# A change to a kernel

A Trainium2 kernel in Tile. Each change is traced through the code before it is run; then its result is given, and at the end why.

## The inputs

The reference program's inputs, by name, type and shape:

~~~text
x: float32 [32, 64, 256]
cond_1024: float32 [32, 256]
L0_cond_Wx: float32 [256, 1024]
L0_cond_Wh: float32 [256, 1024]
L0_cond_b: float32 [1024]
L0_ffn_k0: bool [512, 1024]
L0_ffn_k1: bool [1024, 1024]
L0_ffn_k2: bool [1024, 256]
L0_ffn_s0: float32 []
L0_ffn_s1: float32 []
L0_ffn_s2: float32 []
~~~

## The kernel

This version passes the check below.

~~~python
from collections import deque
from contextlib import ExitStack
import concourse.bass as bass
import concourse.tile as tile
from concourse import mybir
from concourse.bass import ts
from concourse._compat import with_exitstack
F32 = mybir.dt.float32
F32R = mybir.dt.float32r
U8 = mybir.dt.uint8
AF = mybir.ActivationFunctionType
ALU = mybir.AluOpType
PSUM = bass.MemoryType.PSUM
@with_exitstack
def lstm_ffn(ctx: ExitStack, tc: tile.TileContext, x, cond, wx_d, wh_d, b_d, k0_d, k1_d, k2_d, s0_d, s1_d, s2_d, out):
    nc = tc.nc
    P = 128
    N, T, D = x.shape
    H = cond.shape[1]
    G = 4 * H
    NQ = 4
    HQ = H // NQ
    F0 = k0_d.shape[1]
    F1 = k1_d.shape[1]
    FC0, FC1 = F0 // P, F1 // P
    SB = 16
    NB = T // SB
    TB = SB * N
    SH = 4
    AHEAD = 12
    X_STEPS = 21
    FIRST_CHORE = 2
    W2_STEP = 24
    WARM_UP = 8
    SUM_STEP = 28
    const = ctx.enter_context(tc.tile_pool(name="const", bufs=1))
    wpool = ctx.enter_context(tc.tile_pool(name="wx", bufs=1))
    xpool = ctx.enter_context(tc.tile_pool(name="x", bufs=4))
    gpool = ctx.enter_context(tc.tile_pool(name="xg", bufs=28))
    apool = ctx.enter_context(tc.tile_pool(name="act", bufs=24))
    hpool = ctx.enter_context(tc.tile_pool(name="hist", bufs=2))
    cell = ctx.enter_context(tc.tile_pool(name="cell", bufs=2))
    upool = ctx.enter_context(tc.tile_pool(name="bits", bufs=4))
    ps_g = ctx.enter_context(tc.tile_pool(name="ps_g", bufs=1, space=PSUM))
    ps_f = ctx.enter_context(tc.tile_pool(name="ps_f", bufs=4, space=PSUM))
    ps_o = ctx.enter_context(tc.tile_pool(name="ps_o", bufs=2, space=PSUM))
    ctx.enter_context(tc.manual_schedule())
    def act(shape, dtype, name):
        return apool.tile(shape, dtype, tag="act", name=name)
    xq = {}
    def load_x(i, half, engines, part=slice(0, SB // 2)):
        if part.start == 0:
            xq[i, half] = xpool.tile([P, SB // 2, HQ], F32, tag="x", name=f"x{i}_{half}")
        t0 = i * SB + half * (SB // 2)
        for q in range(NQ):
            engines[q % len(engines)].dma_start(
                out=xq[i, half][q * N : (q + 1) * N, part],
                in_=x[:, t0 + part.start : t0 + part.stop, ts(q, HQ)],
            )
    bias_tile = const.tile([P, 352], F32, name="bias")
    bias = bias_tile[:, : 4 * HQ].rearrange("p (g j) -> p g j", g=4)
    wh = const.tile([P, 2, G], F32, name="wh")
    wx = wpool.tile([P, 2, G], F32, tag="wx", name="wx")
    w0 = const.tile([P, 2, F0], F32R, name="w0")
    w1 = const.tile([P, FC0, F1], F32R, name="w1")
    w2 = const.tile([P, 2, FC1, P], F32R, name="w2")
    warm = const.tile([P, 40], F32, name="warm")
    nc.vector.memset(warm, 0.0)
    idle = const.tile([P, 512], mybir.dt.bfloat16, name="idle")
    nc.vector.memset(idle, 0.0)
    first = warm[:, 4 : 4 + N]
    nc.vector.memset(first[:1], 1.0)
    b_row = [act([P, 2, H], F32, f"b_row{i}") for i in range(2)]
    for t in b_row:
        nc.vector.memset(t, 0.0)
    def load_gates(t, w_d, pair, engines, chunks=slice(0, 2)):
        w_rows = w_d.rearrange("(p b) g -> p b g", b=2)
        cols = ts(pair, 2 * H)
        if len(engines) == 1:
            halves = [slice(0, P)]
        else:
            halves = [slice(0, P // 2), slice(P // 2, P)]
        for engine, half in zip(engines, halves):
            engine.dma_start(out=t[half, chunks, cols], in_=w_rows[half, chunks, cols])
    both = [nc.sync, nc.scalar]
    load_x(0, 0, both)
    for k in range(2):
        for pair, engine in enumerate(both):
            load_gates(wx, wx_d, pair, [engine], slice(k, k + 1))
    load_x(0, 1, both)
    for pair in range(2):
        load_gates(wh, wh_d, pair, both)
    nc.scalar.activation(warm[:, 1:2], warm[:, :1], AF.Sigmoid)
    h_first = const.tile([P, HQ], F32, name="h_first")
    nc.gpsimd.dma_start(out=h_first, in_=cond.rearrange("n (q j) -> q n j", q=NQ))
    b_rows = b_d.rearrange("(o g h) -> o g h", o=1, g=4)
    for i in range(2):
        nc.gpsimd.dma_start(out=b_row[i][:1], in_=b_rows[:, ts(i, 2)])
    scales = []
    for i, s_d in enumerate((s0_d, s1_d, s2_d)):
        s = const.tile([P, 1], F32, name=f"s{i}")
        nc.gpsimd.dma_start(out=s, in_=s_d.partition_broadcast(P))
        scales.append(s)
    load_x(1, 0, [nc.sync])
    load_x(1, 1, [nc.sync])
    k0_rows = k0_d.rearrange("(s p b) g -> s p b g", s=2, b=2)
    k0_bits = []
    for i in range(2):
        t = act([P, 2, F0], U8, f"k0_{i}")
        nc.sync.dma_start(out=t, in_=k0_rows[i])
        k0_bits.append(t)
    sgn2, nsgn2, nsgn = [], [], []
    for i, s in enumerate(scales[:2]):
        g2 = const.tile([P, 1], F32, name=f"sgn2_{i}")
        nc.gpsimd.tensor_scalar(g2, s, 0.0, 4.0, ALU.is_ge, ALU.mult)
        nc.gpsimd.tensor_scalar(g2, g2, -2.0, 0.0, ALU.add, ALU.add)
        gn2 = const.tile([P, 1], F32, name=f"nsgn2_{i}")
        nc.gpsimd.tensor_scalar(gn2, g2, -1.0, 0.0, ALU.mult, ALU.add)
        gn = const.tile([P, 1], F32, name=f"nsgn_{i}")
        nc.gpsimd.tensor_scalar(gn, g2, -0.5, 0.0, ALU.mult, ALU.add)
        sgn2.append(g2)
        nsgn2.append(gn2)
        nsgn.append(gn)
    total = const.tile([P, 1], F32, name="total")
    nc.gpsimd.tensor_tensor(total, scales[0], sgn2[0], ALU.mult)
    nc.gpsimd.tensor_tensor(total, total, scales[1], ALU.mult)
    nc.gpsimd.tensor_tensor(total, total, sgn2[1], ALU.mult)
    nc.gpsimd.tensor_tensor(total, total, scales[2], ALU.mult)
    minus1 = const.tile([P, 1], F32, name="minus1")
    nc.gpsimd.memset(minus1, -1.0)
    k1_rows = k1_d.rearrange("(k p) f -> k p f", p=P)
    k2_rows = k2_d.rearrange("(k p) f -> p k f", p=P)
    bits = {}
    def load_bits(i):
        if i >= FC0 + 2:
            return
        t = bits[i] = upool.tile([P, 1024], U8, tag="bits", name=f"bits{i}")
        if i < FC0:
            nc.sync.dma_start(out=t, in_=k1_rows[i])
        else:
            nc.sync.dma_start(out=t.rearrange("p (k f) -> p k f", k=4), in_=k2_rows[:, ts(i - FC0, 4), :])
    def make_w0(k, half):
        cols = ts(half, F0 // 2)
        tmp = act([P, F0 // 2], F32, f"w0t{k}{half}")
        nc.scalar.activation(tmp, k0_bits[0][:, k, cols], AF.Identity, scale=sgn2[0])
        return lambda: nc.vector.scalar_tensor_tensor(
            w0[:, k, cols], k0_bits[1][:, k, cols], nsgn2[0], tmp, ALU.mult, ALU.add
        )
    def make_w1(k):
        nc.scalar.activation(w1[:, k, :], bits[k], AF.Identity, bias=nsgn[1], scale=sgn2[1])
        load_bits(4 + k)
    def make_w2(k, m):
        nc.scalar.activation(
            w2[:, m, ts(k, 4)].rearrange("p k (q j) -> p k q j", q=NQ),
            bits[FC0 + k].rearrange("p (k q m j) -> p m k q j", k=4, q=NQ, m=2)[:, m],
            AF.Identity,
            bias=minus1,
            scale=2.0,
        )
    xT = {}
    def turn_x(i, half, part=slice(0, SB // 2)):
        if part.start == 0:
            xT[i, half] = act([P, SB // 2, 2, N], F32, f"xT{i}_{half}")
        nc.vector.transpose(
            xT[i, half][:, part], xq[i, half][:, part].rearrange("p t (j b) -> p t b j", b=2)
        )
    wx_q = wx.rearrange("p k (g q j) -> p k q g j", g=4, q=NQ)
    wh_q = wh.rearrange("p k (g q j) -> p k q g j", g=4, q=NQ)
    xg = {}
    load = [0]
    left_over = [2]
    turns = deque()
    def x_part(p, t, k, slots, start):
        i, s = divmod(t, SB // 2)
        for q in range(NQ):
            nc.tensor.matmul(
                p[q * N : (q + 1) * N, t % 2, slots],
                xT[i // 2, i % 2][:, s, k, :],
                wx_q[:, k, q, slots],
                start=start,
                stop=False,
                skip_group_check=True,
            )
    def x_bank(t):
        return ps_f.tile([P, 2, 4, HQ], F32, tag="pf", name=f"px{t}")
    def evict_x(p, t):
        xg[t] = gpool.tile([P, 2, 4 * HQ], F32, tag="xg", name=f"xg{t}")
        b = bias.rearrange("p g j -> p (g j)").unsqueeze(1).to_broadcast([P, 2, 4 * HQ])
        load[0] += 1
        nc.vector.tensor_tensor(xg[t], p.rearrange("p t g j -> p t (g j)"), b, ALU.add)
    def next_x(half):
        if half < 2 * NB:
            load[0] += 1
            turn_x(*divmod(half, 2))
            if half + 4 < 2 * NB:
                load_x(*divmod(half + 4, 2), [nc.sync])
    def x_products(t0, t1):
        for t in range(t0, t1, 2):
            p = x_bank(t)
            for s in range(2):
                for k in range(2):
                    start = s == 0 and k == 0
                    passes = min(left_over[0], 2)
                    if passes == 1:
                        x_part(p, t + s, k, slice(0, 2), start)
                        yield 1
                        x_part(p, t + s, k, slice(2, 4), False)
                    else:
                        x_part(p, t + s, k, slice(0, 4), start)
                    if s == 1 and k == 1:
                        evict_x(p, t)
                        half, left = divmod(t + 2, SB // 2)
                        if left == 2 and half + 1 < 2 * NB:
                            turns.append(half + 1)
                        if left == 6 and turns:
                            next_x(turns.popleft())
                    yield passes
    hist, hparts = {}, {}
    gate_banks = [ps_g.tile([P, TB], F32, tag=f"gates{i}", name=f"gates{i}") for i in range(2)]
    gates = [g[:, : 2 * HQ].rearrange("p (g j) -> p g j", j=HQ) for g in gate_banks]
    def gates_from_h(t, hT):
        for i, g in enumerate(gates):
            for k in range(2):
                for q in range(NQ):
                    nc.tensor.matmul(
                        g[q * N : (q + 1) * N],
                        hT[:, k, :],
                        wh_q[:, k, q, ts(i, 2)],
                        start=False,
                        stop=(k == 1),
                        skip_group_check=True,
                    )
    def gates_from_x(t):
        x_t = xg[t // 2 * 2][:, t % 2].rearrange("p (g j) -> p g j", g=4)
        for i, g in enumerate(gates):
            nc.scalar.copy(g, x_t[:, ts(i, 2)])
    def cell_step(t, c):
        sig = cell.tile([P, 3, HQ], F32, tag="sig", name=f"sig{t}")
        cand = cell.tile([P, HQ], F32, tag="cand", name=f"cand{t}")
        nc.scalar.activation(sig[:, 0:2, :], gates[0], AF.Sigmoid)
        nc.scalar.activation(cand, gates[1][:, 1], AF.Tanh)
        nc.scalar.activation(sig[:, 2, :], gates[1][:, 0], AF.Sigmoid)
        kept = cell.tile([P, HQ], F32, tag="kept", name=f"kept{t}")
        nc.vector.tensor_mul(kept, sig[:, 1, :], c)
        new = cell.tile([P, HQ], F32, tag="new", name=f"new{t}")
        nc.vector.tensor_mul(new, sig[:, 0, :], cand)
        c = cell.tile([P, HQ], F32, tag="c", name=f"c{t}")
        nc.vector.tensor_add(c, kept, new)
        th = cell.tile([P, HQ], F32, tag="th", name=f"th{t}")
        nc.scalar.activation(th, c, AF.Tanh)
        h = cell.tile([P, HQ], F32, tag="h", name=f"h{t}")
        nc.vector.tensor_mul(h, sig[:, 2, :], th)
        i, s = divmod(t, SH)
        if s == 0:
            hist[i] = hpool.tile([P, 2, SH * N], F32, tag="hist", name=f"hist{i}")
        hT = hist[i][:, :, ts(s, N)]
        nc.vector.transpose(hT, h.rearrange("p (j b) -> p b j", b=2))
        if t + 1 < T:
            gates_from_x(t + 1)
        return c, hT
    def split_h(i):
        b, s = divmod(i, SB // SH)
        if s == 0:
            hparts[b] = (
                hpool.tile([P, 2, TB], F32R, tag="hhi", name=f"hhi{b}"),
                hpool.tile([P, 2, TB], F32R, tag="hlo", name=f"hlo{b}"),
            )
        hi, lo = (p[:, :, ts(s, SH * N)] for p in hparts[b])
        full = hist.pop(i)
        nc.scalar.copy(hi, full)
        nc.vector.tensor_tensor(lo, full, hi, ALU.subtract)
    def evict(p, name):
        hi, lo = (act([P, TB], F32R, f"{name}{s}") for s in "hl")
        load[0] += 1
        nc.scalar.activation(hi, p, AF.Relu)
        nc.vector.scalar_tensor_tensor(lo, p, 0.0, hi, ALU.max, ALU.subtract)
        return hi, lo
    def output(b, po):
        for half in range(2):
            o = act([P, SB // 2, 2, 32], F32, f"o{b}_{half}")
            for m in range(2):
                turn_out(o, po[m][:, ts(half, TB // 2)], m)
                yield
            o = o.rearrange("p t m j -> p t (m j)")
            scale_out(o, xq[b, half])
            store(b, half, o, [nc.sync])
            yield
    def store(b, half, o, engines):
        t0 = b * SB + half * (SB // 2)
        for q in range(NQ):
            engines[q % len(engines)].dma_start(
                out=out[:, t0 : t0 + SB // 2, ts(q, HQ)], in_=o[q * N : (q + 1) * N]
            )
    def turn_out(o, p, m):
        nc.vector.transpose(o[:, :, m, :], p.rearrange("p (t n) -> p t n", n=N))
    def scale_out(o, res):
        nc.vector.scalar_tensor_tensor(o, o, total, res, ALU.mult, ALU.add)
    K2, F2, CB = FC0 // 2, F1 // 2, TB // 2
    sums = {}
    def make_sum(s, k):
        a11, a21 = w1[:, k, :F2], w1[:, k, F2:]
        a12, a22 = w1[:, K2 + k, :F2], w1[:, K2 + k, F2:]
        if s == 4:
            if k == 0:
                sums[s] = wpool.tile([P, K2, F2], F32R, tag="wx", name="s4")
            t = sums[s][:, k]
        else:
            t = gpool.tile([P, F2], F32R, tag="xg", name=f"s{s}_{k}")
        in0, in1, op = {
            1: (a21, a22, ALU.add),
            2: (sums.get((1, k)), a11, ALU.subtract),
            3: (a11, a21, ALU.subtract),
            4: (a12, sums.get((2, k)), ALU.subtract),
        }[s]
        nc.vector.tensor_tensor(t, in0, in1, op)
        sums[s, k] = t
    def parts(pool, tag, name):
        return [pool.tile([P, 2, CB], F32R, tag=tag, name=f"{name}{s}") for s in "hl"]
    def last_block(b):
        hi, lo = hparts.pop(b)
        full, b11, b2, t, a1 = [], {}, {}, {}, {}
        t2 = hpool.tile([P, K2, CB], F32, tag="hlo", name="t2")
        u = hpool.tile([P, 2, 2, CB], F32, tag="hhi", name="u")
        def quarter(i, k):
            return {1: full[k][:, 0], 2: t2[:, k], 3: full[k][:, 1], 4: full[K2 + k][:, 0]}[i]
        def differ(i, k):
            in0, in1 = {
                1: (full[k][:, 1], full[k][:, 0]),
                2: (full[K2 + k][:, 1], full[k][:, 0]),
                3: (full[K2 + k][:, 1], full[k][:, 1]),
                4: (full[K2 + k][:, 0], t2[:, k]),
            }[i]
            nc.vector.tensor_tensor(quarter(i, k), in0, in1, ALU.subtract)
        def split(i, k):
            if k % 2 == 0:
                t[i, k // 2] = parts(gpool, "xg", f"t{i}_{k}")
            h, l = (a[:, k % 2] for a in t[i, k // 2])
            nc.scalar.copy(h, quarter(i, k))
            nc.vector.tensor_tensor(l, quarter(i, k), h, ALU.subtract)
        def side(i):
            return lambda k, n: t[i, k // 2][n][:, k % 2]
        def product(bank, pair, a, b, first, last):
            for i in range(2):
                for k in range(K2):
                    for n in range(2):
                        nc.tensor.matmul(
                            bank[pair][:, i],
                            a(k)[:, ts(2 * pair + i, P)],
                            b(k, n),
                            start=first and i == 0 and k == 0 and n == 0,
                            stop=last and k == K2 - 1 and n == 1,
                            skip_group_check=True,
                        )
        def bank(name):
            return [ps_f.tile([P, 2, CB], F32, tag="pf", name=f"{name}{pair}") for pair in range(2)]
        def take(rows, half, pair, p):
            h, l = parts(apool, "act", f"c{rows}{half}_{pair}")
            nc.scalar.activation(h, p, AF.Relu)
            nc.vector.scalar_tensor_tensor(l, p, 0.0, h, ALU.max, ALU.subtract)
            for i in range(2):
                a1[rows * K2 + 2 * pair + i, half] = h[:, i], l[:, i]
        def take_sum(rows, half, pair, p, c):
            nc.vector.tensor_tensor(c, p, c, ALU.add)
            take(rows, half, pair, c)
        for m in range(FC0):
            p = ps_f.tile([P, TB], F32, tag="pf", name=f"p0_{b}_{m}")
            for n, (k, a) in enumerate(((0, hi), (0, lo), (1, hi), (1, lo))):
                nc.tensor.matmul(p, w0[:, k, ts(m, P)], a[:, k, :], start=(n == 0), stop=(n == 3))
            f = act([P, 2, CB], F32, f"f_{m}")
            full.append(f)
            nc.scalar.activation(f.rearrange("p c n -> p (c n)"), p, AF.Relu)
            if m < K2:
                if m % 2 == 0:
                    b11[m // 2] = parts(apool, "act", f"b11_{m}")
                h, l = (t[:, m % 2] for t in b11[m // 2])
                f = f[:, 0]
            else:
                b2[m - K2] = h, l = parts(apool, "act", f"b2_{m}")
            nc.scalar.copy(h, f)
            nc.vector.tensor_tensor(l, f, h, ALU.subtract)
            if m > K2:
                for i in (1, 2):
                    differ(i, m - K2 - 1)
            yield
        for half in range(2):
            load_x(b, half, [nc.sync])
        for i in (1, 2):
            differ(i, K2 - 1)
        x = bank("x")
        q = [g.rearrange("p (i n) -> p i n", i=2) for g in gate_banks]
        for pair in range(2):
            product(x, pair, lambda k: w1[:, k, :F2], lambda k, n: b11[k // 2][n][:, k % 2], True, False)
            nc.scalar.copy(q[pair], x[pair])
            for k in range(2):
                split(2, 2 * pair + k)
        for pair in range(2):
            product(x, pair, lambda k: w1[:, K2 + k, :F2], lambda k, n: b2[k][n][:, 0], False, True)
        for k in range(K2):
            split(1, k)
        for pair in range(2):
            take(0, 0, pair, x[pair])
        for pair in range(2):
            product(q, pair, lambda k: sums[2, k], side(2), False, False)
        nc.scalar.copy(u[:, 0], q[0])
        for i in (3, 4):
            for k in range(K2):
                differ(i, k)
            for k in range(K2):
                split(i, k)
            if i == 3:
                nc.scalar.copy(u[:, 1], q[1])
        v = [act([P, 2, CB], F32, f"v{pair}") for pair in range(2)]
        for pair in range(2):
            product(q, pair, lambda k: sums[1, k], side(1), False, False)
            nc.scalar.copy(v[pair], q[pair])
        r = bank("r")
        for pair in range(2):
            product(r, pair, lambda k: sums[3, k], side(3), True, False)
        for pair in range(2):
            take_sum(1, 1, pair, r[pair], v[pair])
        for pair in range(2):
            product(r, pair, lambda k: w1[:, K2 + k, F2:], side(4), False, True)
            take_sum(1, 0, pair, r[pair], u[:, pair])
        for pair in range(2):
            product(q, pair, lambda k: sums[4, k], lambda k, n: b2[k][n][:, 1], False, True)
            take(0, 1, pair, q[pair])
        po = [ps_o.tile([P, TB], F32, tag="po", name=f"po{b}_{m}") for m in range(2)]
        po_half = {
            (0, 0): po[0][:, :CB],
            (0, 1): po[0][:, CB:],
            (1, 0): po[1][:, :CB],
            (1, 1): ps_f.tile([P, TB], F32, tag="pf", name=f"po{b}_2")[:, :CB],
        }
        def layer2(half, m, ks, first, last):
            for k in ks:
                for n in range(2):
                    nc.tensor.matmul(
                        po_half[half, m],
                        w2[:, m, k],
                        a1[k, half][n],
                        start=first and k == ks[0] and n == 0 and (half, m) != (0, 1),
                        stop=last and k == ks[-1] and n == 1,
                        skip_group_check=True,
                    )
        os = [act([P, SB // 2, 2, 32], F32, f"o{b}_{half}") for half in range(2)]
        for ks in (range(K2), range(K2, FC0)):
            for m in range(2):
                layer2(0, m, ks, ks[0] == 0, ks[0] > 0)
        for m in range(2):
            turn_out(os[0], po_half[0, m], m)
        o = os[0].rearrange("p t m j -> p t (m j)")
        scale_out(o, xq[b, 0])
        store(b, 0, o, [nc.sync, nc.scalar])
        for m in range(2):
            layer2(1, m, [*range(K2, FC0), *range(K2)], True, True)
            turn_out(os[1], po_half[1, m], m)
            scale_out(os[1][:, :, m, :], xq[b, 1][:, :, ts(m, 32)])
        store(b, 1, os[1].rearrange("p t m j -> p t (m j)"), [nc.sync, nc.scalar])
    def ffn_block(b):
        hi, lo = hparts.pop(b)
        a0 = []
        for m in range(FC0):
            p = ps_f.tile([P, TB], F32, tag="pf", name=f"p0_{b}_{m}")
            for n, (k, a) in enumerate(((0, hi), (0, lo), (1, hi), (1, lo))):
                nc.tensor.matmul(p, w0[:, k, ts(m, P)], a[:, k, :], start=(n == 0), stop=(n == 3))
                if n < 3:
                    yield 1
            a0.append(evict(p, f"a0_{b}_{m}"))
            yield 1
        for half in range(2):
            load_x(b, half, [nc.sync])
        po = [ps_o.tile([P, TB], F32, tag="po", name=f"po{b}_{m}") for m in range(2)]
        a1 = {}
        def layer2(pairs):
            for m, k in pairs:
                for n in range(2):
                    nc.tensor.matmul(
                        po[m], w2[:, m, k], a1[k][n], start=(k == 0 and n == 0), stop=(k == FC1 - 1 and n == 1)
                    )
                    yield 1
        p1 = {}
        order = [(m, k) for ks in (range(0, 6), range(6, FC0)) for m in (0, 1) for k in ks]
        order += [(m, k) for m in range(2, FC1) for k in range(FC0)]
        for m, k in order:
            if k == 0:
                p1[m] = ps_f.tile([P, TB], F32, tag="pf", name=f"p1_{b}_{m}")
            for n in range(2):
                nc.tensor.matmul(
                    p1[m],
                    w1[:, k, ts(m, P)],
                    a0[k][n],
                    start=(k == 0 and n == 0),
                    stop=(k == FC0 - 1 and n == 1),
                )
                if not (k == FC0 - 1 and n == 1):
                    yield 1
            if k == FC0 - 1:
                a1[m] = evict(p1.pop(m), f"a1_{b}_{m}")
                yield 1
                if m >= 2 and m < FC1 - 1:
                    yield from layer2([(0, m - 2), (1, m - 2)])
        last = FC1 - 1
        yield from layer2([(0, last - 2), (0, last - 1), (1, last - 2)])
        yield from layer2([(0, last), (1, last - 1), (1, last)])
        outputs.append(output(b, po))
    outputs = deque()
    p_idle = ps_f.tile([P, TB], F32, tag="pf", name="p_idle")
    for g in gate_banks:
        nc.tensor.matmul(g, idle[:, :P], idle, start=True, stop=True)
    for n in range(WARM_UP):
        nc.tensor.matmul(p_idle, idle[:, :P], idle, start=True, stop=True)
    turn_x(0, 0, slice(0, SB // 4))
    turn_x(0, 0, slice(SB // 4, SB // 2))
    for i in range(4):
        load_bits(i)
    for half in range(2):
        load_x(2, half, [nc.sync])
    hT = const.tile([P, 2, N], F32, name="hT_first")
    c = cell.tile([P, HQ], F32, tag="c", name="c_first")
    nc.vector.memset(c, 0.0)
    def copy_bias():
        p_bias = ps_o.tile([P, 4, HQ], F32, tag="po", name="p_bias")
        for q in range(NQ):
            for i, t in enumerate(b_row):
                nc.tensor.matmul(
                    p_bias[q * N : (q + 1) * N, 2 * i : 2 * i + 2],
                    first,
                    t.rearrange("p g (q j) -> p q g j", q=NQ)[:, q],
                    start=(i == 0),
                    stop=True,
                    skip_group_check=True,
                )
        nc.vector.tensor_copy(bias, p_bias)
    banks = [x_bank(t) for t in range(0, SB // 2, 2)]
    for slots in (slice(0, 2), slice(2, 4)):
        for t in range(SB // 2):
            x_part(banks[t // 2], t, 0, slots, t % 2 == 0 and slots.start == 0)
    copy_bias()
    for t in range(SB // 2):
        x_part(banks[t // 2], t, 1, slice(0, 4), False)
        if t % 2:
            evict_x(banks[t // 2], t - 1)
            if t == 1:
                turn_x(0, 1)
    nc.vector.transpose(hT, h_first.rearrange("p (j b) -> p b j", b=2))
    for _ in x_products(SB // 2, AHEAD):
        pass
    gates_from_x(0)
    def ffn():
        for b in range(NB - 1):
            yield from ffn_block(b)
        yield from last_block(NB - 1)
    chores = deque()
    chores += [lambda k=k, h=h: make_w0(k, h) for k in range(2) for h in range(2)]
    chores += [lambda k=k: make_w1(k) for k in range(FC0)]
    chores2 = deque(lambda k=k, m=m: make_w2(k, m) for k in range(2) for m in range(2))
    sum_parts = deque(lambda s=s, k=k: make_sum(s, k) for k in range(K2) for s in range(1, 5))
    splits, w0_parts = deque(), deque()
    work = x_products(AHEAD, T)
    total_x = (T - AHEAD) * 4
    total_ffn = (NB - 1) * (4 * FC0 + 2 * FC0 * FC1 + 4 * FC1)
    done = 0
    for t in range(T):
        load[0] = 0
        gates_from_h(t, hT)
        c, hT = cell_step(t, c)
        if t % SH == SH - 1:
            splits.append(t // SH)
        if outputs:
            load[0] += 1
            if next(outputs[0], "end") == "end":
                outputs.popleft()
        if t == X_STEPS:
            work, done = ffn(), 0
        goal = (t + 1) * total_x // X_STEPS if t < X_STEPS else (t + 1 - X_STEPS) * total_ffn // (T - X_STEPS)
        while done < goal:
            left_over[0] = goal - done
            done += next(work)
        if t == X_STEPS - 1:
            next(work, None)
        if turns and load[0] < 2:
            next_x(turns.popleft())
        if splits and (load[0] < 2 or t >= X_STEPS or t == SH * splits[0] + 2 * SH - 1):
            split_h(splits.popleft())
        else:
            if t >= FIRST_CHORE and chores:
                part = chores.popleft()()
                if part is not None:
                    w0_parts.append(part)
            elif t >= W2_STEP and chores2:
                chores2.popleft()()
            if w0_parts and (load[0] < 2 or t == X_STEPS - 1):
                w0_parts.popleft()()
            if sum_parts and t >= SUM_STEP and load[0] < 2:
                sum_parts.popleft()()
    assert not sum_parts
    for _ in work:
        if outputs and next(outputs[0], "end") == "end":
            outputs.popleft()
_INS = [
    "x", "cond_1024", "L0_cond_Wx", "L0_cond_Wh", "L0_cond_b",
    "L0_ffn_k0", "L0_ffn_k1", "L0_ffn_k2", "L0_ffn_s0", "L0_ffn_s1", "L0_ffn_s2",
]
def kernel(**inputs):
    import numpy as _np
    import concourse.bacc as _bacc
    import concourse.tile as _tile
    from concourse import mybir as _mybir
    from concourse.bass_utils import run_bass_kernel_spmd as _run
    nc = _bacc.Bacc("TRN2", target_bir_lowering=False, num_devices=1)
    arrays, args = {}, []
    for name in _INS:
        a = _np.ascontiguousarray(inputs[name])
        arrays[f"in_{name}_dram"] = a
        args.append(nc.dram_tensor(f"in_{name}_dram", a.shape, _mybir.dt.from_np(a.dtype), kind="ExternalInput").ap())
    x = inputs["x"]
    args.append(nc.dram_tensor("out_dram", x.shape, _mybir.dt.float32, kind="ExternalOutput").ap())
    with _tile.TileContext(nc) as tc:
        lstm_ffn(tc, *args)
    r = _run(nc, [arrays], core_ids=[0])
    return r.results[0]["out_dram"]
~~~

## The check

Each version is built for the chip and then run in the instruction-level simulator with its race detector on. The run must end, and the outputs must be finite and agree with the reference within bounds. A version can fail by a data race, a semaphore race, a deadlock, NaN or inf, wrong values, a read of memory that it has not written, or a refusal by the build. The simulator fills memory that was never written with NaN and refuses most reads of bytes that still belong to an earlier tile. Tile gives a tile its slot at its first write; tiles of one tag take their slots in the order in which the code first writes them, while other ready work may be reordered; a deadlock over slots is found when the kernel is built.

## Change 1, to the kernel above

~~~diff
--- before.py
+++ after.py
@@ -28,10 +28,15 @@
     TB = SB * N
     SH = 4
     AHEAD = 12
-    X_STEPS = 21
+    X_STEPS = 20
+    FIRST_QUARTERS = 5
+    QUARTERS = [
+        [(5, 1), (5, 7)], [(5, 2), (5, 6)], [(5, 5), (6, 1)], [(5, 3), (5, 4)], [(6, 7), (6, 6)], [(6, 2), (6, 5)],
+        [(7, 1), (6, 3)], [(6, 4), (7, 7)], [(7, 6), (7, 2)], [(7, 5)], [(7, 3), (7, 4)],
+    ]
     FIRST_CHORE = 2
     W2_STEP = 24
-    WARM_UP = 8
+    WARM_UP = 6
     SUM_STEP = 28
     const = ctx.enter_context(tc.tile_pool(name="const", bufs=1))
     wpool = ctx.enter_context(tc.tile_pool(name="wx", bufs=1))
@@ -146,9 +151,11 @@
         return lambda: nc.vector.scalar_tensor_tensor(
             w0[:, k, cols], k0_bits[1][:, k, cols], nsgn2[0], tmp, ALU.mult, ALU.add
         )
-    def make_w1(k):
-        nc.scalar.activation(w1[:, k, :], bits[k], AF.Identity, bias=nsgn[1], scale=sgn2[1])
-        load_bits(4 + k)
+    def make_w1(k, half):
+        cols = ts(half, F1 // 2)
+        nc.scalar.activation(w1[:, k, cols], bits[k][:, cols], AF.Identity, bias=nsgn[1], scale=sgn2[1])
+        if half:
+            load_bits(4 + k)
     def make_w2(k, m):
         nc.scalar.activation(
             w2[:, m, ts(k, 4)].rearrange("p k (q j) -> p k q j", q=NQ),
@@ -168,6 +175,7 @@
     wh_q = wh.rearrange("p k (g q j) -> p k q g j", g=4, q=NQ)
     xg = {}
     load = [0]
+    copies = [0]
     left_over = [2]
     turns = deque()
     def x_part(p, t, k, slots, start):
@@ -192,6 +200,8 @@
         if half < 2 * NB:
             load[0] += 1
             turn_x(*divmod(half, 2))
+            if half >= FIRST_QUARTERS:
+                differences.extend((half, ns) for ns in ((1, 3), (2, 4)))
             if half + 4 < 2 * NB:
                 load_x(*divmod(half + 4, 2), [nc.sync])
     def x_products(t0, t1):
@@ -210,11 +220,95 @@
                     if s == 1 and k == 1:
                         evict_x(p, t)
                         half, left = divmod(t + 2, SB // 2)
-                        if left == 2 and half + 1 < 2 * NB:
+                        if left == 2 and half + 1 < FIRST_QUARTERS:
                             turns.append(half + 1)
                         if left == 6 and turns:
                             next_x(turns.popleft())
                     yield passes
+    wx_sum, x_sum, xq_banks, xg_quarter, uv = {}, {}, {}, {}, {}
+    differences = deque()
+    def sum_wx():
+        a11, a12 = wx[:, 0, : 2 * H], wx[:, 1, : 2 * H]
+        a21, a22 = wx[:, 0, 2 * H :], wx[:, 1, 2 * H :]
+        for i in (1, 2, 3, 4):
+            t = wx_sum[i] = act([P, 2 * H], F32, f"sx{i}")
+            in0, in1, op = {
+                1: (a21, a22, ALU.add),
+                2: (wx_sum[1], a11, ALU.subtract),
+                3: (a11, a21, ALU.subtract),
+                4: (a12, wx_sum.get(2), ALU.subtract),
+            }[i]
+            nc.gpsimd.tensor_tensor(t, in0, in1, op)
+    def x_quarter(i, k, half):
+        return xT[i // 2, i % 2][:, ts(half, SB // 4), k]
+    def differ_x(i, ns):
+        if i not in x_sum:
+            x_sum[i] = act([P, 4, SB // 4, N], F32, f"tx{i}")
+        t = x_sum[i]
+        b11, b12, b21, b22 = (x_quarter(i, k, half) for k in range(2) for half in range(2))
+        load[0] += 1
+        for n in ns:
+            in0, in1 = {1: (b12, b11), 2: (b22, t[:, 0]), 3: (b22, b12), 4: (b21, t[:, 1])}[n]
+            nc.vector.tensor_tensor(t[:, n - 1], in0, in1, ALU.subtract)
+    def quarter_bank(pool, tag, name):
+        return pool.tile([P, SB // 4, 2, HQ], F32, tag=tag, name=name)
+    def bias_of(pair):
+        b = bias[:, ts(pair, 2)].rearrange("p g j -> p (g j)")
+        return b.unsqueeze(1).to_broadcast([P, SB // 4, 2 * HQ])
+    def flat(p):
+        return p.rearrange("p t g j -> p t (g j)")
+    def take_x(i, pair, half, p, other):
+        t = xg_quarter[i, pair, half] = gpool.tile([P, SB // 4, 2, HQ], F32, tag="xg", name=f"xq{i}_{pair}{half}")
+        load[0] += 1
+        nc.vector.tensor_tensor(flat(t), flat(p), other, ALU.add)
+    def x_products_of(i, n):
+        banks = xq_banks.setdefault(i, {})
+        pair_of = {1: 0, 2: 0, 3: None, 4: 1, 5: None, 6: None, 7: None}
+        x, q, r = (banks.get(s) for s in "xqr")
+        if n == 1:
+            x = banks["x"] = quarter_bank(ps_f, "pf", f"qx{i}")
+            turns.append(i + 1)
+        if n == 7:
+            r = banks["r"] = quarter_bank(ps_f, "pf", f"qr{i}")
+            copies[0] += 1
+            nc.scalar.copy(flat(r), bias_of(1))
+        weights = {
+            1: (wx[:, 0], 0), 2: (wx[:, 1], 0), 4: (wx[:, 1], 2 * H),
+            3: (wx_sum[4], 0), 5: (wx_sum[1], 0), 6: (wx_sum[2], 0), 7: (wx_sum[3], 0),
+        }[n]
+        w = weights[0][:, weights[1] : weights[1] + 2 * H].rearrange("p (g q j) -> p q g j", g=2, q=NQ)
+        if n in (1, 2, 3):
+            b = {1: (0, 0), 2: (1, 0), 3: (1, 1)}[n]
+            b = x_quarter(i, *b)
+        else:
+            b = x_sum[i][:, {5: 0, 6: 1, 7: 2, 4: 3}[n]]
+        p = {1: x, 2: x, 7: r, 4: r}.get(n, q)
+        for s in range(SB // 4):
+            for k in range(NQ):
+                nc.tensor.matmul(
+                    p[k * N : (k + 1) * N, s],
+                    b[:, s],
+                    w[:, k],
+                    start=(n == 1 and s == 0),
+                    stop=(n in (2, 3, 4)),
+                    skip_group_check=True,
+                )
+        if n == 1:
+            q = banks["q"] = quarter_bank(ps_o, "po", f"qq{i}")
+            copies[0] += 1
+            nc.scalar.copy(q, x)
+        elif n == 2:
+            take_x(i, 0, 0, x, bias_of(0))
+        elif n in (6, 5):
+            t = uv[i, n] = act([P, SB // 4, 2, HQ], F32, f"uv{i}_{n}")
+            copies[0] += 1
+            nc.scalar.copy(t, q)
+            if n == 5:
+                take_x(i, 1, 1, r, flat(t))
+        elif n == 3:
+            take_x(i, 0, 1, q, bias_of(0))
+        elif n == 4:
+            take_x(i, 1, 0, r, flat(uv[i, 6]))
     hist, hparts = {}, {}
     gate_banks = [ps_g.tile([P, TB], F32, tag=f"gates{i}", name=f"gates{i}") for i in range(2)]
     gates = [g[:, : 2 * HQ].rearrange("p (g j) -> p g j", j=HQ) for g in gate_banks]
@@ -231,9 +325,13 @@
                         skip_group_check=True,
                     )
     def gates_from_x(t):
-        x_t = xg[t // 2 * 2][:, t % 2].rearrange("p (g j) -> p g j", g=4)
+        half, s = divmod(t, SB // 2)
         for i, g in enumerate(gates):
-            nc.scalar.copy(g, x_t[:, ts(i, 2)])
+            if half < FIRST_QUARTERS:
+                x_t = xg[t // 2 * 2][:, t % 2].rearrange("p (g j) -> p g j", g=4)[:, ts(i, 2)]
+            else:
+                x_t = xg_quarter[half, i, s // (SB // 4)][:, s % (SB // 4)]
+            nc.scalar.copy(g, x_t)
     def cell_step(t, c):
         sig = cell.tile([P, 3, HQ], F32, tag="sig", name=f"sig{t}")
         cand = cell.tile([P, HQ], F32, tag="cand", name=f"cand{t}")
@@ -507,6 +605,9 @@
     p_idle = ps_f.tile([P, TB], F32, tag="pf", name="p_idle")
     for g in gate_banks:
         nc.tensor.matmul(g, idle[:, :P], idle, start=True, stop=True)
+    zeros = [ps_o.tile([P, TB], F32, tag="po", name=f"zeros{i}") for i in range(2)]
+    for z in zeros:
+        nc.tensor.matmul(z, idle[:, :P], idle, start=True, stop=True)
     for n in range(WARM_UP):
         nc.tensor.matmul(p_idle, idle[:, :P], idle, start=True, stop=True)
     turn_x(0, 0, slice(0, SB // 4))
@@ -519,14 +620,14 @@
     c = cell.tile([P, HQ], F32, tag="c", name="c_first")
     nc.vector.memset(c, 0.0)
     def copy_bias():
-        p_bias = ps_o.tile([P, 4, HQ], F32, tag="po", name="p_bias")
+        p_bias = zeros[0][:, : 4 * HQ].rearrange("p (g j) -> p g j", g=4)
         for q in range(NQ):
             for i, t in enumerate(b_row):
                 nc.tensor.matmul(
                     p_bias[q * N : (q + 1) * N, 2 * i : 2 * i + 2],
                     first,
                     t.rearrange("p g (q j) -> p q g j", q=NQ)[:, q],
-                    start=(i == 0),
+                    start=False,
                     stop=True,
                     skip_group_check=True,
                 )
@@ -536,6 +637,7 @@
         for t in range(SB // 2):
             x_part(banks[t // 2], t, 0, slots, t % 2 == 0 and slots.start == 0)
     copy_bias()
+    sum_wx()
     for t in range(SB // 2):
         x_part(banks[t // 2], t, 1, slice(0, 4), False)
         if t % 2:
@@ -552,16 +654,17 @@
         yield from last_block(NB - 1)
     chores = deque()
     chores += [lambda k=k, h=h: make_w0(k, h) for k in range(2) for h in range(2)]
-    chores += [lambda k=k: make_w1(k) for k in range(FC0)]
+    chores += [lambda k=k, h=h: make_w1(k, h) for k in range(FC0) for h in range(2)]
     chores2 = deque(lambda k=k, m=m: make_w2(k, m) for k in range(2) for m in range(2))
     sum_parts = deque(lambda s=s, k=k: make_sum(s, k) for k in range(K2) for s in range(1, 5))
     splits, w0_parts = deque(), deque()
-    work = x_products(AHEAD, T)
-    total_x = (T - AHEAD) * 4
+    t_quarters = FIRST_QUARTERS * SB // 2
+    work = x_products(AHEAD, t_quarters)
+    total_x = (t_quarters - AHEAD) * 4 + sum(4 * len(row) for row in QUARTERS)
     total_ffn = (NB - 1) * (4 * FC0 + 2 * FC0 * FC1 + 4 * FC1)
     done = 0
     for t in range(T):
-        load[0] = 0
+        load[0] = copies[0] = 0
         gates_from_h(t, hT)
         c, hT = cell_step(t, c)
         if t % SH == SH - 1:
@@ -573,26 +676,42 @@
         if t == X_STEPS:
             work, done = ffn(), 0
         goal = (t + 1) * total_x // X_STEPS if t < X_STEPS else (t + 1 - X_STEPS) * total_ffn // (T - X_STEPS)
+        if t == X_STEPS - len(QUARTERS) - 2:
+            turns.append(FIRST_QUARTERS)
+        if X_STEPS - len(QUARTERS) <= t < X_STEPS:
+            for i, n in QUARTERS[t - X_STEPS + len(QUARTERS)]:
+                while turns and turns[0] <= i:
+                    next_x(turns.popleft())
+                while differences and differences[0][0] <= i and n > 2:
+                    differ_x(*differences.popleft())
+                x_products_of(i, n)
+                done += 4
         while done < goal:
             left_over[0] = goal - done
             done += next(work)
         if t == X_STEPS - 1:
             next(work, None)
+        if differences and load[0] < 2:
+            differ_x(*differences.popleft())
         if turns and load[0] < 2:
             next_x(turns.popleft())
         if splits and (load[0] < 2 or t >= X_STEPS or t == SH * splits[0] + 2 * SH - 1):
             split_h(splits.popleft())
-        else:
-            if t >= FIRST_CHORE and chores:
-                part = chores.popleft()()
-                if part is not None:
-                    w0_parts.append(part)
-            elif t >= W2_STEP and chores2:
-                chores2.popleft()()
-            if w0_parts and (load[0] < 2 or t == X_STEPS - 1):
-                w0_parts.popleft()()
-            if sum_parts and t >= SUM_STEP and load[0] < 2:
-                sum_parts.popleft()()
+            load[0] += 1
+            copies[0] += 1
+        while t >= FIRST_CHORE and chores and copies[0] < 2:
+            copies[0] += 1
+            part = chores.popleft()()
+            if part is not None:
+                w0_parts.append(part)
+        if t >= W2_STEP and chores2 and copies[0] < 1:
+            chores2.popleft()()
+        while w0_parts and (load[0] < 2 or t == X_STEPS - 1):
+            load[0] += 1
+            w0_parts.popleft()()
+        if sum_parts and t >= SUM_STEP and load[0] < 2:
+            sum_parts.popleft()()
+    assert not chores and not chores2
     assert not sum_parts
     for _ in work:
         if outputs and next(outputs[0], "end") == "end":
~~~

### Trace

1. Hunks in order.
 - Constants: `X_STEPS` 20, `FIRST_QUARTERS` 5, an 11-row `QUARTERS`, `WARM_UP` 6.
 - `make_w1` is split into column halves of `w1`/`bits`.
 - `copies` is a new counter; `next_x` queues `differences`; `x_products` stops queueing turns at half 5.
 - New: `sum_wx` (GpSimd, tag act), `differ_x`, `take_x` (tag xg), and `x_products_of` (tags pf, po, act).
 - `gates_from_x` reads `xg_quarter` for halves 5 to 7.
 - Two `zeros` tiles in tag po; `p_bias` becomes a view of `zeros[0]` with `start=False`.
 - `sum_wx()` is called after `copy_bias()`; the main loop gets new turn, difference, chore and split rules.

2. Shapes. The indices imply N=32, HQ=64, H=256, T=64, NB=4 and 8 halves, with FC0=8 and K2=4. A quarter tile [P,4,2,64] is 512 fp32, one bank or 2 KiB, the size of the other act and xg tiles. No pool's `bufs` changes, so SBUF does not grow. PSUM remains 2+4+2 banks.

3. Is the algebra right? With a11, a12 = wx chunks 0, 1 of gate pair 0 and a21, a22 of pair 1, `sum_wx` gives S1=a21+a22, S2=S1-a11, S3=a11-a21, S4=a12-S2. `differ_x` gives T1=b12-b11, T2=b22-T1, T3=b22-b12, T4=b21-T2. Bank x holds P1+P2, which is C11. Bank q holds P1, then +S2T2 (saved in `uv[i, 6]`), then +S1T1 (saved in `uv[i, 5]`), then +S4b22, which is C12. Bank r holds bias+S3T3; adding `uv[i, 5]` gives C22. After a22·T4 it adds `uv[i, 6]` and gives C21. The sign of T4 suits that sum. Keys `(i, pair, half)` match `xg_quarter[half, i, s // (SB // 4)]`.

4. Does the table respect this order? Half 5: 1,7,2,6,5,3,4. Half 6: 1,7,6,2,5,3,4. Half 7: 1,7,6,2,5,3,4. Each has 6 before 5, 7 before 5, and 5 before 3 and 4. All seven appear for each, 21 entries.

5. Are x data and differences written before use? At t=7 `turns.append(FIRST_QUARTERS)` queues 5 behind 4. Half 4 is queued after the t=24 bank (56 units, t=5) and popped at the latest when the t=28 bank evicts (72 units, t=7), before its first use at 80 units. At (5,1), t=9, the `turns[0] <= i` loop turns half 5 if needed. At n=7 both difference pairs are drained, (1,3) before (2,4), so T1 precedes T2. Entry 1 queues `i + 1`; 8 is a no-op under `half < 2 * NB`. x loads for halves 6 and 7 come from `next_x(2)` and `next_x(3)`. Closed.

6. Do the written-bits let ScalarE seeds accumulate? The Trainium skill's PSUM page states that VectorE/ScalarE writes leave the bits alone and a matmul without `first_mm` adds only where the bit is set. For q, `zeros` are 512-column matmuls on 128 partitions with `start=True`, setting every bit in both po banks. `copy_bias` uses `start=False`, so it clears none and adds to zeros. qq5, qq6 and qq7 never use start, so their seeds survive. For r, the prior pf tenants are `p_idle`, the `x_bank` tiles, qx and earlier r tiles; all but r write all 512 columns after a clearing start, and r never uses start. So r's bits are set. Within qx, s=0 starts each quadrant; s=1 to 3 then overwrite clear columns and set them.

7. Can pf or po slots deadlock? `total_x` is 28*4+84=196, so goals rise 9.8 per step; 88 at t=8 is exactly 11 x banks. Then t=9 allocates qx5, qr5, x bank 12; t=11 qx6; t=13 qr6, then bank 12 evicts before bank 13; t=15 qx7; t=16 (6,4) releases qr6 before qr7; bank 13 ends at t=17, and bank 14 uses 8 units at t=18 and t=19. At most four are live, and each tile is finished before the fourth following allocation. In po, qq7 at t=15 follows qq5's last read at t=12; ffn's po comes after t=20. Units end at 196, so `next(work)` does not run dry.

8. act and xg slots. By the end of the x phase act has 2+2+8+4+4+3+6=29 tiles in 24 slots; tile 25 onward can take b_row's and later slots, already spent. sx tiles die at t=19, before the ffn allocations that follow. xg has 20+12 tiles in 28 slots, as many as before; the first ones are consumed by early gate copies. The sums from t=28 find spent slots. Closed.

9. Are weights made before their readers? From t=2 to 8 two chores per step, less splits. Rows at t=9 to 19 leave 0,1,0,2,0,1,1,1,1,1,2 places. That is 24 less at most 5 for splits, and t=20 adds up to two, so all 20 chores are in by about t=20. w0 comes first and `t == X_STEPS - 1` flushes its VectorE half. w1 is first read after 32 ffn units, at t=22. For w2, `copies[0] < 1` holds at t=24 and 25, split 5 having gone at t=23. The goal at t=25 is 78, and w2 is first read past unit 80, at t=26. Both parts for k=0 to 3 are then written; the second two follow at 26 and 28, ahead of their use near t=32.

10. Splits: `t == SH * splits[0] + 2 * SH - 1` forces split 3 at t=19, before block 0 reads `hparts[0]` at t=20, and also before hist slots recycle. The sum chores: walking loads from t=28 with evicts at 120, 140, 160, 180, 196 and so on, and outputs at t=35 to 41, gives eligible steps 28 to 34, 38, 41, 42, 44 to 49, sixteen in all. The assert holds, and `sums[1]`–`sums[4]` are complete before `last_block`.

11. Operand legality. GpSimd `tensor_tensor` reads only SBUF (`wx`, sx). `take_x` has one PSUM input with `other` in SBUF. ScalarE may read x and write q, both PSUM, in fp32. Stationary `b[:, s]` is [128,32]; output partitions start at 0, 32, 64, 96. `s4` takes wx's slot only at t≥28, after the last wx read. Tile supplies the cross-engine waits, so no printed access goes unordered.

12. Forecast: the riskiest new access is the matmul accumulating onto ScalarE's seed in q; the `zeros` matmuls with `start=True` over whole banks, with `start=False` in `copy_bias`, close it. Chore timing comes next and holds with margin. No fault was found; a pass is expected.

Verdict before the run: it passes the check (chance of passing: 88 in 100).

### Result

The version passed the check.

## Why change 1 passed

A near version read memory that it had not written, or went out of bounds:

~~~text
RuntimeError: Attempt to read data for sbuf tensor w0_93 (id: 9) accessed memory that's uninitialized
~~~

From that version to this one (the hunks that bear on the fault; 8 others are left out):

~~~diff
--- before.py
+++ after.py
@@ -692,15 +698,19 @@
         if splits and (load[0] < 2 or t >= X_STEPS or t == SH * splits[0] + 2 * SH - 1):
             split_h(splits.popleft())
-        else:
-            if t >= FIRST_CHORE and chores:
-                part = chores.popleft()()
-                if part is not None:
-                    w0_parts.append(part)
-            elif t >= W2_STEP and chores2:
-                chores2.popleft()()
-            if w0_parts and (load[0] < 2 or t == X_STEPS - 1):
-                w0_parts.popleft()()
-            if sum_parts and t >= SUM_STEP and load[0] < 2:
-                sum_parts.popleft()()
+            load[0] += 1
+            copies[0] += 1
+        while t >= FIRST_CHORE and chores and copies[0] < 2:
+            copies[0] += 1
+            part = chores.popleft()()
+            if part is not None:
+                w0_parts.append(part)
+        if t >= W2_STEP and chores2 and copies[0] < 1:
+            chores2.popleft()()
+        while w0_parts and (load[0] < 2 or t == X_STEPS - 1):
+            load[0] += 1
+            w0_parts.popleft()()
+        if sum_parts and t >= SUM_STEP and load[0] < 2:
+            sum_parts.popleft()()
+    assert not chores and not chores2
     assert not sum_parts
     for _ in work:
~~~

The tight place is `w0`. `make_w0` has ScalarE write `tmp` and returns a closure, and VectorE writes `w0` when that closure leaves `w0_parts`. The code decides the rule: every closure must be issued before `ffn()`, which starts at t=20, reads its columns.

The near version's message names `w0`. There the flush sat in the `else` behind `split_h`, and each step released at most one closure. With the values printed for this version (`FIRST_CHORE = 2`), a recount of `load` gives one release before t=19, at t=6; at t=1 nothing is queued yet. Step 3 went to a split, and `load[0]` reached 2 at t=2, 4, 5 and on most later steps. At t=18 `load[0]` was 1, but `split_h(3)` took the branch. At t=19 the `t == X_STEPS - 1` clause released one of the three left.

By that count both closures for k=1 were still queued when FFN unit 3, at t=20, read the columns of half 0. The message gives no column and eight hunks are not printed, so which closure was missing is only likely.

In this version `while w0_parts and (load[0] < 2 or t == X_STEPS - 1):` stands outside the split branch and loops. One closure goes at t=6 and the other three at t=19, all before the first FFN matmul.

The new ScalarE seeds in q and r hold too. The whole-bank `start=True` matmuls on `zeros` and the full x banks leave the written-bits set, and the Trainium skill's PSUM page says ScalarE writes do not change them.

On a chip. No chip run of this version is shown, and a pass in the simulator leaves that open.

The trace in hindsight. The forecast was right. Step 9 decided it with "`t == X_STEPS - 1` flushes its VectorE half", though it did not count the three closures flushed there.

Step 5 is false in "queues 5 behind 4": half 4 was already turned at t=5, where `load[0]` was 1, so half 5 stands alone at t=7.

Step 8 is false in "already spent" for the slot of `k0_bits[1]`: the three closures issued at t=19 still read it, after `uv[7, 6]`, the 28th act tile, is written at t=17. Other act slots, such as that of `xT[0, 0]`, were free by then.

Step 10 is false in "forces split 3 at t=19": split 3 goes at t=18 through `load[0] < 2`. It is also false in "44 to 49": t=49 has the evictions at units 388 and 392, so the sixteenth sum falls at t=52. The assert still holds.

The result settles, for the simulator, the seeded banks, the slots and the order of the quarters.

To carry over. When a write is deferred through a queue, count the entries left at the last step before its readers start, and check whether the final flush releases all of them and can be skipped by another branch.
